# A change to a kernel

A Trainium2 kernel in Tile for eight cores. Each change is traced through the code before it is run; then its result is given, and at the end why.

## The inputs

From the reference program:

~~~python
kernel_name = 'mk_decoder_postln_d1_seqx_r4_33bc7c'
~~~

The reference program's inputs, by name, type and shape, before any split over the cores:

~~~text
x: bfloat16 [16, 256, 256]
ctx_2048: bfloat16 [16, 77, 512]
L0_attn_Wqkv: bfloat16 [256, 768]
L0_attn_Wproj: bfloat16 [256, 256]
L0_attn_bproj: bfloat16 [256]
L0_xattn_w_qkv: bfloat16 [768, 256]
L0_xattn_w_proj: bfloat16 [256, 256]
L0_xattn_b_proj: bfloat16 [256]
L0_ffn_router_w: bfloat16 [8, 256]
L0_ffn_router_b: bfloat16 [8]
L0_ffn_gate_w: bfloat16 [8, 1024, 256]
L0_ffn_up_w: bfloat16 [8, 1024, 256]
L0_ffn_down_w: bfloat16 [8, 256, 1024]
~~~

## The kernel

This version passes the check below.

~~~python
import contextlib
import concourse.bass as bass
import concourse.tile as tile
from concourse import mybir
from concourse.libnrt import PhysicalAddress, get_dma_mask_from_physical, logical_to_physical_core_id
FP32 = mybir.dt.float32
BF16 = mybir.dt.bfloat16
U32 = mybir.dt.uint32
AF = mybir.ActivationFunctionType
ALU = mybir.AluOpType
AX = mybir.AxisListType
B = 2
N = 256
C = 256
H = 16
D = 16
NC = 77
T = 4
E = 8
F = 1024
CAP = 96
MAIN = 64
REM = 32
EPS = 1e-5
NEG = -1e30
GROUPS = [list(range(8))]
def input_shard_spec():
    all8 = ("core_a", "core_b", "hbm")
    return {
        "x": (all8, None, None),
        "ctx_2048": (all8, None, None),
        "L0_ffn_gate_w": (all8, None, None),
        "L0_ffn_up_w": (all8, None, None),
        "L0_ffn_down_w": (all8, None, None),
    }
def first_bits(mask, n):
    out = 0
    for _ in range(n):
        low = mask & -mask
        assert low, "too few engines"
        out |= low
        mask ^= low
    return out
def bc(ap, pos, n):
    v = ap.unsqueeze(pos)
    shape = list(v.shape)
    shape[pos] = n
    return v.to_broadcast(shape)
def kernel(tc, ins, outs):
    nc = tc.nc
    ins = {k: v[tuple(slice(None) for _ in v.shape)] for k, v in ins.items()}
    x, ctx = ins["x"], ins["ctx_2048"]
    out = outs[0][:, :, :]
    wqkv, wproj, bproj = ins["L0_attn_Wqkv"], ins["L0_attn_Wproj"], ins["L0_attn_bproj"]
    wqkv2, wproj2, bproj2 = ins["L0_xattn_w_qkv"], ins["L0_xattn_w_proj"], ins["L0_xattn_b_proj"]
    rw, rb = ins["L0_ffn_router_w"], ins["L0_ffn_router_b"]
    gw, uw, dw = ins["L0_ffn_gate_w"], ins["L0_ffn_up_w"], ins["L0_ffn_down_w"]
    with contextlib.ExitStack() as ctxs, tc.sbuf_pool(name="sb", bufs=1) as sb, tc.psum_pool(name="ps", bufs=1) as ps, \
         tc.manual_schedule(engines={mybir.EngineType.PE, mybir.EngineType.Activation}):
        def tl(name, shape, dt=BF16, tag=None, bufs=1):
            return sb.tile(shape, dt, name=name, tag=tag or name, bufs=bufs)
        def bank(tag, shape, dt=FP32):
            return ps.tile(shape, dt, name=tag, tag=tag, bufs={"sc": 2, "av": 2, "m": 2}[tag])
        queue = []
        now = [0]
        def later(n, fn):
            queue.append((now[0] + n, len(queue), fn))
        def tick():
            now[0] += 1
            while True:
                due = [q for q in queue if q[0] <= now[0]]
                if not due:
                    return
                q = min(due, key=lambda q: q[:2])
                queue.remove(q)
                q[2]()
        def flush():
            while queue:
                tick()
        x_sb = [tl(f"x_sb{b}", [128, 2, C]) for b in range(B)]
        w_qkv = tl("w_qkv", [128, 2, 768])
        nc.sync.dma_start(x_sb[0][:], x[0].rearrange("(u p) c -> p u c", p=128))
        nc.scalar.dma_start(w_qkv[:], wqkv.rearrange("(k p) c -> p k c", p=128))
        nc.sync.dma_start(x_sb[1][:], x[1].rearrange("(u p) c -> p u c", p=128))
        raw = tl("raw", [128, 6144])
        gw_n = raw[:, 0:2048].rearrange("p (k c) -> p k c", c=C)
        uw_n = raw[:, 2048:4096].rearrange("p (k c) -> p k c", c=C)
        dw_n = raw[:, 4096:6144].rearrange("p (k c) -> p k c", c=F)
        nc.sync.dma_start(gw_n, gw.rearrange("e (k p) c -> p (e k) c", p=128))
        nc.scalar.dma_start(uw_n, uw.rearrange("e (k p) c -> p (e k) c", p=128))
        nc.sync.dma_start(dw_n, dw.rearrange("e (k p) c -> p (e k) c", p=128))
        w_proj = tl("w_proj", [128, 2, C])
        nc.scalar.dma_start(w_proj[:], wproj.rearrange("(k p) c -> p k c", p=128))
        bp_bc = tl("bp_bc", [128, C])
        nc.sync.dma_start(bp_bc[:], bproj.partition_broadcast(128))
        w2_n = tl("w2_n", [128, 6, C])
        nc.sync.dma_start(w2_n[:], wqkv2.rearrange("(k p) c -> p k c", p=128))
        ctx_sb = tl("ctx_sb", [NC, B, 512])
        nc.sync.dma_start(ctx_sb[:], ctx.rearrange("b m c -> m b c"))
        wp2_n = tl("wp2_n", [128, 2, C])
        nc.sync.dma_start(wp2_n[:], wproj2.rearrange("(k p) c -> p k c", p=128))
        bp2_bc = tl("bp2_bc", [128, C])
        nc.sync.dma_start(bp2_bc[:], bproj2.partition_broadcast(128))
        rw_n = tl("rw_n", [E, C])
        nc.sync.dma_start(rw_n[:], rw)
        rb_n = tl("rb_n", [1, E])
        nc.sync.dma_start(rb_n[:], rb.unsqueeze(0))
        ones = tl("ones", [128, 128])
        nc.vector.memset(ones[:], 1.0)
        warm = bank("av", [128, 512])
        for _ in range(20):
            nc.tensor.matmul(warm[:, 0:128], ones[:], ones[:], start=True, stop=True)
        ident = tl("ident", [128, 128])
        nc.gpsimd.affine_select(out=ident[:], in_=ones[:], pattern=[[-1, 128]], compare_op=ALU.is_equal,
                                fill=0.0, base=0, channel_multiplier=1)
        hmask = tl("hmask", [128, 8, 64])
        nc.gpsimd.memset(hmask[:], 1.0)
        nc.gpsimd.affine_select(out=hmask[:], in_=hmask[:], pattern=[[-16, 8], [0, 64]], compare_op=ALU.is_ge,
                                fill=0.0, base=0, channel_multiplier=1)
        nc.gpsimd.affine_select(out=hmask[:], in_=hmask[:], pattern=[[16, 8], [0, 64]], compare_op=ALU.is_ge,
                                fill=0.0, base=15, channel_multiplier=-1)
        identf = tl("identf", [128, 128], FP32)
        nc.gpsimd.tensor_copy(identf[:], ident[:])
        neghalf = tl("neghalf", [128, 1], FP32)
        nc.gpsimd.memset(neghalf[:], -0.5)
        KS = [0, 56, 120, 176]
        band = tl("band", [80, 4, 64])
        nc.gpsimd.memset(band[:], 0.0)
        for j in range(4):
            off = KS[j] - 64 * j
            nc.gpsimd.affine_select(out=band[:, j, :], in_=band[:, j, :], pattern=[[1, 64]], compare_op=ALU.is_ge,
                                    fill=NEG, base=8 - off, channel_multiplier=-1)
            nc.gpsimd.affine_select(out=band[:, j, :], in_=band[:, j, :], pattern=[[-1, 64]], compare_op=ALU.is_ge,
                                    fill=NEG, base=8 + off, channel_multiplier=1)
        v1 = [tl(f"v1{b}", [80, 4, H, 17]) for b in range(B)]
        v2 = [tl(f"v2{b}", [128, 2, H, 17]) for b in range(B)]
        ve = tl("ve", [NC, B, H, 17])
        for t_ in (v1[0], v1[1], v2[0], v2[1], ve):
            nc.gpsimd.memset(t_[:].rearrange("p a h e -> p (a h) e")[:, :, 16:17], 1.0)
        upper = tl("upper", [128, 128])
        nc.gpsimd.affine_select(out=upper[:], in_=ones[:], pattern=[[1, 128]], compare_op=ALU.is_gt,
                                fill=0.0, base=0, channel_multiplier=-1)
        iota_e = tl("iota_e", [128, E], FP32)
        nc.gpsimd.iota(iota_e[:], pattern=[[1, E]], base=0, channel_multiplier=0, allow_small_or_imprecise_dtypes=True)
        iota_s = tl("iota_s", [128, CAP])
        nc.gpsimd.iota(iota_s[:], pattern=[[1, CAP]], base=1, channel_multiplier=0, allow_small_or_imprecise_dtypes=True)
        x1b = [tl(f"x1b{b}", [128, 2, C], FP32) for b in range(B)]
        x1h = [tl(f"x1h{b}", [128, 2, C]) for b in range(B)]
        x2h = [tl(f"x2h{b}", [128, 2, C], tag=f"x1h{b}") for b in range(B)]
        x2l = [tl(f"x2l{b}", [128, 2, C]) for b in range(B)]
        w_gu = tl("w_gu", [128, E, 4096])
        early = tl("early", [128, E * 2048], tag="w_dn")
        w_mine = tl("w_mine", [128, 6144])
        w2T = tl("w2T", [128, 2, 768])
        wp2T = tl("wp2T", [128, 2, C])
        rwT = tl("rwT", [128, 2, E], FP32)
        keT = tl("keT", [128, 2, B, NC])
        def ln_stats(src):
            st = tl("st", [128, 6], FP32, bufs=4)
            nc.vector.bn_stats(st[:], src)
            mv = tl("mv", [128, 2], FP32, bufs=4)
            nc.vector.bn_aggr(mv[:], st[:])
            rs = tl("rs", [128, 1], FP32, bufs=4)
            nc.vector.tensor_scalar_add(rs[:], mv[:, 1:2], EPS)
            nc.gpsimd.tensor_tensor(rs[:], rs[:], neghalf[:], op=ALU.pow)
            return mv[:, 0:1], rs[:]
        def normalise(eng, dst, src, mr):
            eng.tensor_scalar(dst, src, mr[0], mr[1], op0=ALU.subtract, op1=ALU.mult)
        def broadcast(dst, src):
            with tc.collective(replica_groups=GROUPS, shared_outs=[dst], sems=1) as cc:
                (recv,) = cc.sems
                inc = cc.remote_dma_broadcast_einops(dst, src, remote_sem=recv, repeat="R p f -> S p R f")
                cc.wait_inc(recv, inc, acquire=[dst])
        def to_rank0(cc, sem, dst, src):
            for arm in tc.SwitchCoreId([mybir.EngineType.Pool]):
                rank = arm.logical % 8
                root = logical_to_physical_core_id(arm.logical - rank, arm.node_id_4)
                pa = PhysicalAddress.from_phys(root, node_id=arm.node_id_4)
                mask = first_bits(get_dma_mask_from_physical(int(arm) % 128, root), 8)
                cc.remote_dma(dst[:, rank], src, remote_sem=sem, pid=pa.pnc, routing_id=pa.rid, dma_engine_mask=mask)
                if rank == 0:
                    cc.wait_inc(sem, 64, acquire=[dst])
        weight_tiles = {}
        def weights():
            for wi, wn in enumerate((gw_n, uw_n)):
                for k in range(2):
                    pt = bank("m", [128, 1024], BF16)
                    for f in range(8):
                        nc.tensor.transpose(pt[:, f * 128:(f + 1) * 128], wn[:, f, k * 128:(k + 1) * 128], ident[:])
                    dst = w_mine[:, wi * 2048 + k * 1024: wi * 2048 + (k + 1) * 1024]
                    (nc.scalar.copy if k else nc.vector.tensor_copy)(dst, pt[:])
                    yield
            broadcast(w_gu[:], w_mine[:, 0:4096])
            for g in range(2):
                pt = bank("m", [128, 1024], BF16)
                for f4 in range(4):
                    f = g * 4 + f4
                    for k in range(2):
                        nc.tensor.transpose(pt[:, f4 * 256 + k * 128: f4 * 256 + (k + 1) * 128],
                                            dw_n[:, k, f * 128:(f + 1) * 128], ident[:])
                dst = w_mine[:, 4096 + g * 1024: 4096 + (g + 1) * 1024]
                (nc.scalar.copy if g else nc.vector.tensor_copy)(dst, pt[:])
                yield
            w_dn = weight_tiles["dn"] = tl("w_dn", [128, E, 2048])
            broadcast(w_dn[:], w_mine[:, 4096:6144])
            yield
        def setup2():
            for b in range(B):
                nc.gpsimd.tensor_copy(ve[:, b, :, 0:16], ctx_sb[:, b, 256:512].rearrange("m (h d) -> m h d", d=16))
            for k in range(2):
                pt = bank("m", [128, 1024], BF16)
                for m in range(6):
                    nc.tensor.transpose(pt[:, m * 128:(m + 1) * 128], w2_n[:, m, k * 128:(k + 1) * 128], ident[:])
                (nc.scalar.copy if k else nc.vector.tensor_copy)(w2T[:, k, :], pt[:, 0:768])
                yield
            pt = bank("m", [128, 1024], BF16)
            for k in range(2):
                for m in range(2):
                    nc.tensor.transpose(pt[:, k * 256 + m * 128:k * 256 + (m + 1) * 128], wp2_n[:, m, k * 128:(k + 1) * 128], ident[:])
                nc.tensor.transpose(pt[:, 512 + k * 8:512 + k * 8 + 8], rw_n[:, k * 128:(k + 1) * 128], ident[0:E, 0:E])
            nc.vector.tensor_copy(wp2T[:].rearrange("p k c -> p (k c)"), pt[:, 0:512])
            nc.vector.tensor_copy(rwT[:].rearrange("p k c -> p (k c)"), pt[:, 512:528])
            yield
            pt = bank("m", [128, 1024], BF16)
            for a in range(2):
                for b in range(B):
                    o = (a * 2 + b) * 128
                    nc.tensor.transpose(pt[:, o:o + NC], ctx_sb[:, b, a * 128:(a + 1) * 128], ident[0:NC, 0:NC])
            ptv = pt[:, 0:512].rearrange("p (a b m) -> p a b m", a=2, b=2)[:, :, :, 0:NC]
            nc.vector.tensor_copy(keT[:], ptv)
            yield
        def to_T(src):
            xT = tl("xT", [128, 2, 256], bufs=2)
            pt = bank("m", [128, 2, 2, 128], BF16)
            for k in range(2):
                for u in range(2):
                    nc.tensor.transpose(pt[:, k, u, :], src[:, u, k * 128:(k + 1) * 128], ident[:])
            nc.vector.tensor_copy(xT[:], pt[:].rearrange("p k u t -> p k (u t)"))
            return xT
        def project_q(xT, w):
            q = tl("q", [128, 2, 256], bufs=2)
            pq = bank("m", [128, 2, 256])
            for a in range(2):
                for k in range(2):
                    nc.tensor.matmul(pq[:, a, :], w[:, k, a * 128:(a + 1) * 128], xT[:, k, :], start=k == 0, stop=k == 1)
            nc.scalar.copy(q[:], pq[:])
            return q
        def per_head(q, b, late=None):
            qm_t = tl("qm", [128, 4096]) if b == 0 else late if late is not None else tl("qm1", [128, 6144], tag="raw")
            qm = qm_t[:, 0:4096].rearrange("p (a h q) -> p a h q", a=2, h=8)
            for a in range(2):
                nc.vector.tensor_mul(qm[:, a].rearrange("p h (r q) -> p h r q", r=4),
                                     bc(q[:, a, :].rearrange("p (r q) -> p r q", r=4), 1, 8), bc(hmask[:], 2, 4))
            return qm
        def project_k(xT, w):
            kT = tl("kT", [128, 2, 256], bufs=2)
            pq = bank("m", [128, 2, 256])
            for a in range(2):
                for k in range(2):
                    nc.tensor.matmul(pq[:, a, :], w[:, k, 256 + a * 128:256 + (a + 1) * 128], xT[:, k, :], start=k == 0, stop=k == 1)
            nc.scalar.copy(kT[:], pq[:])
            return kT
        def attn_tail(av, w, resid, done):
            avv = av[:, 0:H * 17].rearrange("p (h e) -> p h e", e=17)
            rc = tl("rc", [128, H], FP32, bufs=4)
            nc.vector.reciprocal(rc[:], avv[:, :, 16])
            ao = tl("ao", [128, H, 16], bufs=2)
            nc.vector.tensor_mul(ao[:], avv[:, :, 0:16], bc(rc[:], 2, 16))
            def step2():
                pt = bank("m", [128, 2, 128], BF16)
                for k in range(2):
                    nc.tensor.transpose(pt[:, k, :], ao[:].rearrange("p h d -> p (h d)")[:, k * 128:(k + 1) * 128], ident[:])
                aoT = tl("aoT", [128, 2, 128], bufs=2)
                (nc.vector.tensor_copy if w is wp2T else nc.scalar.copy)(aoT[:], pt[:])
                def step3():
                    pp = bank("m", [128, C])
                    for k in range(2):
                        nc.tensor.matmul(pp[:], aoT[:, k, :], w[:, k, :], start=k == 0, stop=k == 1)
                    y = tl("y", [128, C], FP32, bufs=2)
                    nc.vector.tensor_add(y[:], pp[:], resid)
                    done(y, ln_stats(y[:]))
                later(1, step3)
            later(1, step2)
        def p1_proj(b, st):
            for u in range(2):
                nc.gpsimd.tensor_add(x1b[b][:, u, :], x_sb[b][:, u, :], bp_bc[:])
            xT = to_T(x_sb[b])
            yield
            q = project_q(xT, w_qkv)
            if b:
                st["q_all"] = q
            else:
                st["q"] = per_head(q, b)
            yield
            st["k"] = project_k(xT, w_qkv)
            yield
            for jp in range(2):
                pv = bank("m", [128, 2, 256])
                for j2 in range(2):
                    c0 = KS[jp * 2 + j2]
                    for k in range(2):
                        nc.tensor.matmul(pv[0:80, j2, :], xT[:, k, c0:c0 + 80], w_qkv[:, k, 512:768], start=k == 0, stop=k == 1)
                (nc.vector.tensor_copy if jp else nc.scalar.copy)(
                    v1[b][:, 2 * jp:2 * jp + 2, :, 0:16], pv[0:80].rearrange("p j (h d) -> p j h d", d=16))
                yield
        def p1_attn(b, st):
            qT, kT = st["q"], st["k"]
            for jp in range(2):
                cell = {}
                for blk in range(2):
                    sc = bank("sc", [128, 2, 8, 64])
                    for j2 in range(2):
                        j = jp * 2 + j2
                        nc.tensor.matmul(sc[0:80, j2], kT[:, blk, KS[j]:KS[j] + 80], qT[:, blk, :, 64 * j:64 * j + 64],
                                         start=True, stop=False)
                        nc.tensor.matmul(sc[0:80, j2], ident[0:80, 0:80], bc(band[:, j, :], 1, 8), start=False, stop=True)
                    pT = tl("pT", [128, 1024], bufs=3)
                    pv = pT[0:80].rearrange("p (j h q) -> p j h q", j=2, h=8)
                    nc.scalar.activation(pv, sc[0:80], AF.Exp, scale=0.25)
                    def do_av(blk=blk, pv=pv, jp=jp, cell=cell):
                        if blk == 0:
                            cell["av"] = bank("av", [128, 512])
                        av = cell["av"]
                        for h8 in range(8):
                            h = blk * 8 + h8
                            for j2 in range(2):
                                nc.tensor.matmul(av[64 * j2:64 * j2 + 64, h * 17:(h + 1) * 17], pv[:, j2, h8, :],
                                                 v1[b][:, jp * 2 + j2, h, :], start=True, stop=True, tile_position=(0, 64 * j2))
                        if blk == 1:
                            def done(y, mr, u=jp):
                                normalise(nc.vector, x1h[b][:, u, :], y[:], mr)
                                normalise(nc.vector, x1b[b][:, u, :], y[:], mr)
                                nc.gpsimd.tensor_add(x1b[b][:, u, :], x1b[b][:, u, :], bp2_bc[:])
                            attn_tail(av, w_proj, x1b[b][:, jp, :], done)
                    later(2, do_av)
                    tick()
                    yield
        def p2_proj(b, st):
            x1T = to_T(x1h[b])
            yield
            st["q"] = per_head(project_q(x1T, w2T), b)
            yield
            st["k"] = project_k(x1T, w2T)
            yield
            pv = bank("m", [128, 2, 256])
            for u in range(2):
                for k in range(2):
                    nc.tensor.matmul(pv[:, u, :], x1T[:, k, u * 128:(u + 1) * 128], w2T[:, k, 512:768], start=k == 0, stop=k == 1)
            nc.vector.tensor_copy(v2[b][:, :, :, 0:16], pv[:].rearrange("p u (h d) -> p u h d", d=16))
            yield
        def p2_attn(b, st):
            qT, kT = st["q"], st["k"]
            cell = {}
            first = [True, True]
            for kb in range(3):
                kp = NC if kb == 0 else 128
                for blk in range(2):
                    for hh in range(2):
                        sc = bank("sc", [128, 4, 256])
                        lhs = keT[:, blk, b, :] if kb == 0 else kT[:, blk, (kb - 1) * 128:kb * 128]
                        for h2 in range(2):
                            h0 = hh * 4 + h2 * 2
                            nc.tensor.matmul(sc[0:kp, 2 * h2:2 * h2 + 2, :], lhs, qT[:, blk, h0:h0 + 2, :], start=True, stop=True)
                        pT = tl("pT", [128, 1024], bufs=3)
                        nc.scalar.activation(pT[0:kp], sc[0:kp].rearrange("p h q -> p (h q)"), AF.Exp, scale=0.25)
                        def do_av(kb=kb, kp=kp, blk=blk, hh=hh, pT=pT):
                            if not cell:
                                cell["av"] = [bank("av", [128, 512]) for _ in range(2)]
                            for h4 in range(4):
                                h = blk * 8 + hh * 4 + h4
                                vv = ve[:, b, h, :] if kb == 0 else v2[b][:, kb - 1, h, :]
                                for u in range(2):
                                    o = h4 * 256 + u * 128
                                    nc.tensor.matmul(cell["av"][u][:, h * 17:(h + 1) * 17], pT[0:kp, o:o + 128], vv,
                                                     start=first[u], stop=kb == 2, skip_group_check=True)
                                    first[u] = False
                            if kb == 2 and blk == 1 and hh == 1:
                                for u in range(2):
                                    def done(y, mr, u=u):
                                        x2f = tl("x2f", [128, C], FP32, bufs=2)
                                        st["x2f", u] = x2f
                                        normalise(nc.vector, x2f[:], y[:], mr)
                                        nc.gpsimd.tensor_copy(x2h[b][:, u, :], x2f[:])
                                        nc.gpsimd.tensor_sub(x2l[b][:, u, :], x2f[:], x2h[b][:, u, :])
                                    attn_tail(cell["av"][u], wp2T, x1b[b][:, u, :], done)
                        later(2, do_av)
                        tick()
                        yield
        def route(b, st):
            pt = bank("m", [128, 2, 2, 128])
            for u in range(2):
                for k in range(2):
                    nc.tensor.transpose(pt[:, u, k, :], s2[b]["x2f", u][:, k * 128:(k + 1) * 128], identf[:])
            x2T = tl("x2T", [128, 2, 2, 128], FP32)
            (nc.scalar.copy if b else nc.vector.tensor_copy)(x2T[:], pt[:])
            yield
            lgp = bank("m", [128, 2, E])
            for u in range(2):
                nc.tensor.matmul(lgp[:, u, :], ones[0:1, :], rb_n[:], start=True, stop=False)
                for k in range(2):
                    nc.tensor.matmul(lgp[:, u, :], x2T[:, u, k, :], rwT[:, k, :], start=False, stop=k == 1)
            m8 = tl("m8", [128, 2, 8], FP32)
            i8 = tl("i8", [128, 2, 8], U32)
            for u in range(2):
                nc.vector.max(m8[:, u, :], lgp[:, u, :])
                nc.vector.max_index(i8[:, u, :], m8[:, u, :], lgp[:, u, :])
            oh = tl("oh", [128, 2, 2, E], FP32)
            nc.vector.tensor_tensor(oh[:], bc(bc(iota_e[:], 1, 2), 1, 2), bc(i8[:, :, 0:2], 3, E), op=ALU.is_equal)
            oh1, oh2 = oh[:, :, 0, :], oh[:, :, 1, :]
            A = tl("A", [128, 2, E])
            nc.vector.tensor_add(A[:], oh1, oh2)
            yield
            pos = bank("m", [128, 2, E])
            nc.tensor.matmul(pos[:], upper[:], A[:], start=True, stop=False, skip_group_check=True)
            nc.tensor.matmul(pos[:, 1, :], ones[:], A[:, 0, :], start=False, stop=True, skip_group_check=True)
            posm = tl("posm", [128, 2, E])
            nc.vector.scalar_tensor_tensor(posm[:], pos[:], 1.0, A[:], op0=ALU.add, op1=ALU.mult)
            P_t = tl("P_t", [128, 2, 768], tag="w_qkv")
            Pm = P_t[:, :, 0:512].rearrange("p u (e s) -> p u e s", e=E)
            Pr = P_t[:, :, 512:768].rearrange("p u (e s) -> p u e s", e=E)
            for u in range(2):
                nc.vector.tensor_tensor(Pm[:, u], bc(iota_s[:, 0:MAIN], 1, E), bc(posm[:, u, :], 2, MAIN), op=ALU.is_equal)
                nc.vector.tensor_tensor(Pr[:, u], bc(iota_s[:, MAIN:CAP], 1, E), bc(posm[:, u, :], 2, REM), op=ALU.is_equal)
            d = tl("d", [128, 2], FP32)
            nc.gpsimd.tensor_sub(d[:], m8[:, :, 0], m8[:, :, 1])
            th = tl("th", [128, 2], FP32)
            nc.scalar.activation(th[:], d[:], AF.Tanh, scale=0.5)
            gate = tl("gate", [128, 2, E], FP32)
            nc.gpsimd.tensor_sub(gate[:], oh1, oh2)
            nc.gpsimd.tensor_mul(gate[:], gate[:], bc(th[:], 2, E))
            nc.gpsimd.tensor_add(gate[:], gate[:], A[:])
            gateb = tl("gateb", [128, 2, E])
            nc.gpsimd.tensor_scalar_mul(gateb[:], gate[:], 0.5)
            G_t = tl("G_t", [128, 6, C], tag="w2_n")
            G_v = G_t[:].rearrange("p a c -> p (a c)").rearrange("p (u f) -> p u f", u=2)
            Gm = G_v[:, :, 0:512].rearrange("p u (e s) -> p u e s", e=E)
            Gr = G_v[:, :, 512:768].rearrange("p u (e s) -> p u e s", e=E)
            for u in range(2):
                nc.gpsimd.tensor_mul(Gm[:, u], Pm[:, u], bc(gateb[:, u, :], 2, MAIN))
                nc.gpsimd.tensor_mul(Gr[:, u], Pr[:, u], bc(gateb[:, u, :], 2, REM))
            st["G"] = Gm, Gr
            yield
            xg = tl("xg", [128, 2, E, CAP], bufs=2)
            st["xg"] = xg
            for P, n, s0 in ((Pm, MAIN, 0), (Pr, REM, MAIN)):
                for k in range(2):
                    px = bank("m", [128, E, n])
                    for u in range(2):
                        nc.tensor.matmul(px[:], x2h[b][:, u, k * 128:(k + 1) * 128], P[:, u].rearrange("p e s -> p (e s)"),
                                         start=u == 0, stop=u == 1)
                    (nc.vector.tensor_copy if k else nc.scalar.copy)(xg[:, k, :, s0:s0 + n], px[:])
                    yield
        def weights_T(b, st):
            Gm, Gr = st["G"]
            WT_t = tl("WT", [128, 2, 768], tag="WT" if b else "w2T")
            WT = WT_t[:].rearrange("p a c -> p (a c)").rearrange("p (a c) -> p a c", c=256)
            st["WT"] = WT
            for c in range(6):
                pt = bank("m", [128, 256], BF16)
                for u in range(2):
                    src = Gm[:, u, 2 * c:2 * c + 2, :] if c < 4 else Gr[:, u, 4 * (c - 4):4 * (c - 4) + 4, :]
                    nc.tensor.transpose(pt[:, u * 128:(u + 1) * 128], src.rearrange("p e s -> p (e s)"), ident[:])
                (nc.scalar.copy if b else nc.vector.tensor_copy)(WT[:, c, :], pt[:])
                yield
        def ffn(b, st):
            xg = st["xg"]
            cell = {}
            hts = {}
            def scatter(c, ysb, last):
                if not cell:
                    acc = cell["acc"] = bank("av", [128, 2, C])
                    for s, src in enumerate((x2h[b], x2l[b])):
                        nc.tensor.matmul(acc[:].rearrange("p u c -> p (u c)"), ident[:], src[:].rearrange("p u c -> p (u c)"),
                                         start=s == 0, stop=False, skip_group_check=True)
                for u in range(2):
                    nc.tensor.matmul(cell["acc"][:, u, :], st["WT"][:, c, u * 128:(u + 1) * 128], ysb[:],
                                     start=False, stop=last, skip_group_check=True)
            def down(c):
                es = [2 * c, 2 * c + 1] if c < 4 else range(4 * (c - 4), 4 * (c - 4) + 4)
                s0, n = (0, MAIN) if c < 4 else (MAIN, REM)
                yp = bank("m", [128, C])
                for f in range(8):
                    for q, e in enumerate(es):
                        nc.tensor.matmul(yp[n * q:n * q + n, :], hts[e][:, f, s0:s0 + n],
                                         weight_tiles["dn"][:, e, f * 256:(f + 1) * 256],
                                         start=f == 0, stop=f == 7, tile_position=(0, n * q), skip_group_check=True)
                ysb = tl("ysb", [128, C], bufs=2)
                nc.scalar.copy(ysb[:], yp[:])
                later(1, lambda: scatter(c, ysb, c == 5))
            for e in range(E):
                hT = tl("hT", [128, 8, CAP], bufs=6)
                hts[e] = hT
                for f2 in range(2):
                    gu = bank("sc", [128, 2, 512])
                    guv = gu[:, :, 0:4 * CAP].rearrange("p w (q s) -> p w q s", q=4)
                    for w in range(2):
                        for q in range(4):
                            f = f2 * 4 + q
                            for k in range(2):
                                o = w * 2048 + k * 1024 + f * 128
                                nc.tensor.matmul(guv[:, w, q, :], w_gu[:, e, o:o + 128], xg[:, k, e, :], start=k == 0, stop=k == 1)
                    sg = tl("sg", [128, 4, CAP], bufs=2)
                    nc.scalar.activation(sg[:], guv[:, 0], AF.Silu)
                    nc.vector.tensor_mul(hT[:, 4 * f2:4 * f2 + 4, :], sg[:], guv[:, 1])
                    if f2 == 1 and e % 2:
                        later(2, lambda c=e // 2: down(c))
                    if f2 == 1 and e % 4 == 3:
                        later(3, lambda c=4 + e // 4: down(c))
                    tick()
                    yield
            st["cell"] = cell
        def landing(b, st):
            ev_t = tl(f"every{b}", [128, 6144], tag="raw" if b == 0 else "w_mine")
            st["ev"] = ev = ev_t[:, 0:16 * C].rearrange("p (r f) -> p r f", r=8)
            nc.gpsimd.memset(ev, 0.0)
        def finish(b, st):
            acc = st["cell"]["acc"]
            res = tl("res", [128, 2, C], tag=f"x_sb{b}")
            for u in range(2):
                mr = ln_stats(acc[:, u, :])
                normalise(nc.vector, res[:, u, :], acc[:, u, :], mr)
            ev = st["ev"]
            to_rank0(home, home.sems[b], ev, res[:].rearrange("p t c -> p (t c)"))
            ov = out.rearrange("(r b) (u p) c -> b u p r c", b=2, p=128)
            ev4 = ev.rearrange("p r (t c) -> p r t c", c=C)
            for u in range(2):
                (nc.scalar if b and u else nc.sync).dma_start(ov[b, u], ev4[:, :, u, :])
            yield
        s1, s2, s3 = [{}, {}], [{}, {}], [{}, {}]
        def idle(n):
            for _ in range(n):
                yield
        def take(g, n):
            for _ in range(n):
                next(g)
                yield
        def pairs(g):
            for _ in g:
                next(g, None)
                yield
        def chain(*gs):
            for g in gs:
                yield from g
        def interleave(main, side, per=1):
            for _ in main:
                for _ in range(per):
                    next(side, None)
            for _ in side:
                pass
        def run(g, ticks=False):
            for _ in g:
                if ticks:
                    tick()
        run(p1_proj(0, s1[0]))
        wt = weights()
        interleave(p1_attn(0, s1[0]), take(wt, 4))
        run(p1_proj(1, s1[1]), ticks=True)
        s1[1]["q"] = per_head(s1[1]["q_all"], 1, early)
        a1 = p1_attn(1, s1[1])
        interleave(a1, chain(setup2(), wt), 2)
        run(p2_proj(0, s2[0]))
        interleave(p2_attn(0, s2[0]), chain(idle(8), p2_proj(1, s2[1])))
        r0, r1 = route(0, s3[0]), route(1, s3[1])
        interleave(p2_attn(1, s2[1]), chain(idle(6), take(r0, 3)))
        dummy = tl("dummy", [128, 1], FP32)
        nc.scalar.activation(dummy[:], neghalf[:], AF.Silu)
        run(r0)
        w0, w1 = weights_T(0, s3[0]), weights_T(1, s3[1])
        for b in range(B):
            landing(b, s3[b])
        home = ctxs.enter_context(tc.collective(replica_groups=GROUPS, shared_outs=[s3[0]["ev"], s3[1]["ev"]], sems=2))
        interleave(ffn(0, s3[0]), chain(idle(3), pairs(w0), idle(2), take(r1, 2), idle(1), take(r1, 1), idle(1), pairs(r1)))
        interleave(ffn(1, s3[1]), chain(pairs(w1), idle(2), finish(0, s3[0])))
        flush()
        run(finish(1, s3[1]))
        ctxs.close()
~~~

## The check

Each version is built for the chip and then run in the instruction-level simulator with its race detector on. The run must end, and the outputs must be finite and agree with the reference within bounds. A version can fail by a data race, a semaphore race, a deadlock, NaN or inf, wrong values, a read of memory that it has not written, or a refusal by the build. The simulator fills memory that was never written with NaN and refuses most reads of bytes that still belong to an earlier tile. Tile gives a tile its slot at its first write; tiles of one tag take their slots in the order in which the code first writes them, while other ready work may be reordered; a deadlock over slots is found when the kernel is built.

## Change 1, to the kernel above

~~~diff
--- before.py
+++ after.py
@@ -23,6 +23,7 @@
 REM = 32
 EPS = 1e-5
 NEG = -1e30
+RC_MIN, RC_MAX = 1e-25, 1e25
 GROUPS = [list(range(8))]
 def input_shard_spec():
     all8 = ("core_a", "core_b", "hbm")
@@ -132,7 +133,7 @@
                                     fill=NEG, base=8 - off, channel_multiplier=-1)
             nc.gpsimd.affine_select(out=band[:, j, :], in_=band[:, j, :], pattern=[[-1, 64]], compare_op=ALU.is_ge,
                                     fill=NEG, base=8 + off, channel_multiplier=1)
-        v1 = [tl(f"v1{b}", [80, 4, H, 17]) for b in range(B)]
+        v1 = [tl(f"v1{b}", [128, 4, H, 17]) for b in range(B)]
         v2 = [tl(f"v2{b}", [128, 2, H, 17]) for b in range(B)]
         ve = tl("ve", [NC, B, H, 17])
         for t_ in (v1[0], v1[1], v2[0], v2[1], ve):
@@ -229,8 +230,8 @@
             ptv = pt[:, 0:512].rearrange("p (a b m) -> p a b m", a=2, b=2)[:, :, :, 0:NC]
             nc.vector.tensor_copy(keT[:], ptv)
             yield
-        def to_T(src):
-            xT = tl("xT", [128, 2, 256], bufs=2)
+        def to_T(src, xT=None):
+            xT = xT or tl("xT", [128, 2, 256], bufs=2)
             pt = bank("m", [128, 2, 2, 128], BF16)
             for k in range(2):
                 for u in range(2):
@@ -252,20 +253,22 @@
                 nc.vector.tensor_mul(qm[:, a].rearrange("p h (r q) -> p h r q", r=4),
                                      bc(q[:, a, :].rearrange("p (r q) -> p r q", r=4), 1, 8), bc(hmask[:], 2, 4))
             return qm
-        def project_k(xT, w):
-            kT = tl("kT", [128, 2, 256], bufs=2)
+        def project_k(xT, w, kT=None):
+            kT = kT or tl("kT", [128, 2, 256], bufs=2)
             pq = bank("m", [128, 2, 256])
             for a in range(2):
                 for k in range(2):
                     nc.tensor.matmul(pq[:, a, :], w[:, k, 256 + a * 128:256 + (a + 1) * 128], xT[:, k, :], start=k == 0, stop=k == 1)
             nc.scalar.copy(kT[:], pq[:])
             return kT
-        def attn_tail(av, w, resid, done):
+        rcs = [tl(f"rcs{b}", [128, 4, H], FP32) for b in range(B)]
+        def attn_tail(av, rc, w, resid, done):
             avv = av[:, 0:H * 17].rearrange("p (h e) -> p h e", e=17)
-            rc = tl("rc", [128, H], FP32, bufs=4)
-            nc.vector.reciprocal(rc[:], avv[:, :, 16])
+            nc.vector.reciprocal(rc, avv[:, :, 16])
             ao = tl("ao", [128, H, 16], bufs=2)
-            nc.vector.tensor_mul(ao[:], avv[:, :, 0:16], bc(rc[:], 2, 16))
+            nc.vector.tensor_mul(ao[:], avv[:, :, 0:16], bc(rc, 2, 16))
+            tail_rest(ao, w, resid, done, later)
+        def tail_rest(ao, w, resid, done, lag):
             def step2():
                 pt = bank("m", [128, 2, 128], BF16)
                 for k in range(2):
@@ -279,8 +282,20 @@
                     y = tl("y", [128, C], FP32, bufs=2)
                     nc.vector.tensor_add(y[:], pp[:], resid)
                     done(y, ln_stats(y[:]))
-                later(1, step3)
-            later(1, step2)
+                lag(1, step3)
+            lag(1, step2)
+        x2f = [[None, None], [None, None]]
+        def x1_done(b, u, dst, y, mr):
+            normalise(nc.vector, dst[:, u, :], y[:], mr)
+            normalise(nc.vector, x1b[b][:, u, :], y[:], mr)
+            nc.gpsimd.tensor_add(x1b[b][:, u, :], x1b[b][:, u, :], bp2_bc[:])
+        def x2_done(b, u, y, mr):
+            if x2f[b][u] is None:
+                x2f[b][u] = tl("x2f", [128, C], FP32, bufs=2)
+            f = x2f[b][u]
+            normalise(nc.vector, f[:], y[:], mr)
+            nc.gpsimd.tensor_copy(x2h[b][:, u, :], f[:])
+            nc.gpsimd.tensor_sub(x2l[b][:, u, :], f[:], x2h[b][:, u, :])
         def p1_proj(b, st):
             for u in range(2):
                 nc.gpsimd.tensor_add(x1b[b][:, u, :], x_sb[b][:, u, :], bp_bc[:])
@@ -301,7 +316,7 @@
                     for k in range(2):
                         nc.tensor.matmul(pv[0:80, j2, :], xT[:, k, c0:c0 + 80], w_qkv[:, k, 512:768], start=k == 0, stop=k == 1)
                 (nc.vector.tensor_copy if jp else nc.scalar.copy)(
-                    v1[b][:, 2 * jp:2 * jp + 2, :, 0:16], pv[0:80].rearrange("p j (h d) -> p j h d", d=16))
+                    v1[b][0:80, 2 * jp:2 * jp + 2, :, 0:16], pv[0:80].rearrange("p j (h d) -> p j h d", d=16))
                 yield
         def p1_attn(b, st):
             qT, kT = st["q"], st["k"]
@@ -325,13 +340,9 @@
                             h = blk * 8 + h8
                             for j2 in range(2):
                                 nc.tensor.matmul(av[64 * j2:64 * j2 + 64, h * 17:(h + 1) * 17], pv[:, j2, h8, :],
-                                                 v1[b][:, jp * 2 + j2, h, :], start=True, stop=True, tile_position=(0, 64 * j2))
+                                                 v1[b][0:80, jp * 2 + j2, h, :], start=True, stop=True, tile_position=(0, 64 * j2))
                         if blk == 1:
-                            def done(y, mr, u=jp):
-                                normalise(nc.vector, x1h[b][:, u, :], y[:], mr)
-                                normalise(nc.vector, x1b[b][:, u, :], y[:], mr)
-                                nc.gpsimd.tensor_add(x1b[b][:, u, :], x1b[b][:, u, :], bp2_bc[:])
-                            attn_tail(av, w_proj, x1b[b][:, jp, :], done)
+                            attn_tail(av, rcs[b][:, jp, :], w_proj, x1b[b][:, jp, :], lambda y, mr, u=jp: x1_done(b, u, x1h[b], y, mr))
                     later(2, do_av)
                     tick()
                     yield
@@ -376,21 +387,98 @@
                                     first[u] = False
                             if kb == 2 and blk == 1 and hh == 1:
                                 for u in range(2):
-                                    def done(y, mr, u=u):
-                                        x2f = tl("x2f", [128, C], FP32, bufs=2)
-                                        st["x2f", u] = x2f
-                                        normalise(nc.vector, x2f[:], y[:], mr)
-                                        nc.gpsimd.tensor_copy(x2h[b][:, u, :], x2f[:])
-                                        nc.gpsimd.tensor_sub(x2l[b][:, u, :], x2f[:], x2h[b][:, u, :])
-                                    attn_tail(cell["av"][u], wp2T, x1b[b][:, u, :], done)
+                                    attn_tail(cell["av"][u], rcs[b][:, 2 + u, :], wp2T, x1b[b][:, u, :], lambda y, mr, u=u: x2_done(b, u, y, mr))
                         later(2, do_av)
                         tick()
                         yield
+        def guard(b):
+            rc = rcs[b][:].rearrange("p a h -> p (a h)")
+            ge = tl("rc_ge", [128, 64], FP32)
+            nc.vector.tensor_scalar(ge[:], rc, RC_MIN, None, op0=ALU.is_ge)
+            ok = tl("rc_ok", [128, 64])
+            nc.vector.scalar_tensor_tensor(ok[:], rc, RC_MAX, ge[:], op0=ALU.is_le, op1=ALU.mult)
+            pk = bank("m", [128, 64])
+            nc.tensor.matmul(pk[0:1, :], ones[:, 0:1], ok[:], start=True, stop=True)
+            n_ok = tl("n_ok", [1, 1], mybir.dt.int32)
+            nc.vector.tensor_reduce(n_ok[:], pk[0:1, :], axis=AX.X, op=ALU.min)
+            yield
+            flag = nc.values_load(n_ok[0:1, 0:1], min_val=0, max_val=128)
+            with tc.If(flag < 128):
+                true_max(b)
+            yield
+        def true_max(b):
+            now_ = lambda n, fn: fn()
+            tag, bufs = ("pT", 3) if b else ("hT", 6)
+            width = {"pT": 1024, "hT": 768}[tag]
+            def scratch(name, cols, dt):
+                t = tl(name, [128, width // (2 if dt == FP32 else 1)], dt, tag=tag, bufs=bufs)
+                return t[:, 0:cols]
+            def heads(kT, qm, u, ctx, mask):
+                ao = tl("ao", [128, H, 16], bufs=2)
+                nk = 256 + (NC if ctx else 0)
+                chunks = [(0, 128), (128, 128)] + ([(256, NC)] if ctx else [])
+                for blk in range(2):
+                    with tc.For_i(0, 8) as h:
+                        sc = bank("sc", [128, 512])
+                        lhs = qm[:, blk, bass.ds(h, 1), u * 128:(u + 1) * 128].rearrange("p o q -> p (o q)")
+                        nc.tensor.matmul(sc[:, 0:256], lhs, kT[:, blk, :], start=True, stop=True)
+                        if ctx:
+                            nc.tensor.matmul(sc[:, 256:nk], lhs, keT[:, blk, b, :], start=True, stop=True)
+                        s_sb = scratch("s_sb", nk, FP32)
+                        if mask is None:
+                            nc.vector.tensor_copy(s_sb, sc[:, 0:nk])
+                        else:
+                            nc.vector.tensor_add(s_sb, sc[:, 0:nk], mask[:, u, :])
+                        mx = tl("mx", [128, 1], FP32)
+                        nc.vector.tensor_reduce(mx[:], s_sb, axis=AX.X, op=ALU.max)
+                        nc.vector.tensor_scalar_mul(mx[:], mx[:], -0.25)
+                        p_sb = scratch("p_sb", nk, BF16)
+                        nc.scalar.activation(p_sb, s_sb, AF.Exp, bias=mx[:], scale=0.25)
+                        pt = bank("m", [128, 3, 128], BF16)
+                        for i, (c0, n) in enumerate(chunks):
+                            nc.tensor.transpose(pt[0:n, i, :], p_sb[:, c0:c0 + n], ident[:])
+                        pT = scratch("p_T", 384, BF16).rearrange("p (i q) -> p i q", i=3)
+                        nc.vector.tensor_copy(pT[:, 0:2, :], pt[:, 0:2, :])
+                        if ctx:
+                            nc.vector.tensor_copy(pT[0:NC, 2, :], pt[0:NC, 2, :])
+                        ov = bank("m", [128, 17])
+                        for i, (c0, n) in enumerate(chunks):
+                            vs = v2[b][:, i] if i < 2 else ve[:, b]
+                            nc.tensor.matmul(ov[:], pT[0:n, i, :], vs[0:n, bass.ds(h + blk * 8, 1), :].rearrange("p o d -> p (o d)"),
+                                             start=i == 0, stop=i == len(chunks) - 1)
+                        ri = tl("ri", [128, 1], FP32)
+                        nc.vector.reciprocal(ri[:], ov[:, 16:17])
+                        nc.vector.tensor_scalar_mul(ao[:, bass.ds(h + blk * 8, 1), :].rearrange("p o d -> p (o d)"), ov[:, 0:16], ri[:])
+                return ao
+            def attention(src, w, w_out, ctx, mask, done):
+                to_T(src, xT)
+                qm = per_head(project_q(xT, w), 0)
+                project_k(xT, w, kT)
+                pv = bank("m", [128, 2, 256])
+                for u in range(2):
+                    for k in range(2):
+                        nc.tensor.matmul(pv[:, u, :], xT[:, k, u * 128:(u + 1) * 128], w[:, k, 512:768], start=k == 0, stop=k == 1)
+                nc.vector.tensor_copy(v2[b][:, :, :, 0:16], pv[:].rearrange("p u (h d) -> p u h d", d=16))
+                for u in range(2):
+                    ao = heads(kT, qm, u, ctx, mask)
+                    tail_rest(ao, w_out, x1b[b][:, u, :], lambda y, mr, u=u: done(u, y, mr), now_)
+            kT = tl("kT", [128, 2, 256], bufs=2)
+            xT = tl("xT", [128, 2, 256], bufs=2)
+            mask = tl("bandq", [128, 2, 256], FP32, tag="x2T")
+            nc.gpsimd.memset(mask[:], 0.0)
+            for u in range(2):
+                nc.gpsimd.affine_select(out=mask[:, u, :], in_=mask[:, u, :], pattern=[[1, 256]], compare_op=ALU.is_ge,
+                                        fill=NEG, base=8 - 128 * u, channel_multiplier=-1)
+                nc.gpsimd.affine_select(out=mask[:, u, :], in_=mask[:, u, :], pattern=[[-1, 256]], compare_op=ALU.is_ge,
+                                        fill=NEG, base=8 + 128 * u, channel_multiplier=1)
+                nc.gpsimd.tensor_add(x1b[b][:, u, :], x_sb[b][:, u, :], bp_bc[:])
+            attention(x_sb[b], w_qkv, w_proj, False, mask, lambda u, y, mr: x1_done(b, u, x2h[b], y, mr))
+            attention(x2h[b], w2T, wp2T, True, None, lambda u, y, mr: x2_done(b, u, y, mr))
         def route(b, st):
             pt = bank("m", [128, 2, 2, 128])
             for u in range(2):
                 for k in range(2):
-                    nc.tensor.transpose(pt[:, u, k, :], s2[b]["x2f", u][:, k * 128:(k + 1) * 128], identf[:])
+                    nc.tensor.transpose(pt[:, u, k, :], x2f[b][u][:, k * 128:(k + 1) * 128], identf[:])
             x2T = tl("x2T", [128, 2, 2, 128], FP32)
             (nc.scalar.copy if b else nc.vector.tensor_copy)(x2T[:], pt[:])
             yield
@@ -410,22 +498,30 @@
             A = tl("A", [128, 2, E])
             nc.vector.tensor_add(A[:], oh1, oh2)
             yield
-            pos = bank("m", [128, 2, E])
-            nc.tensor.matmul(pos[:], upper[:], A[:], start=True, stop=False, skip_group_check=True)
+            pos_t = bank("m", [128, 4, E])
+            pos = pos_t[:, 0:2, :]
+            nc.tensor.matmul(pos, upper[:], A[:], start=True, stop=False, skip_group_check=True)
             nc.tensor.matmul(pos[:, 1, :], ones[:], A[:, 0, :], start=False, stop=True, skip_group_check=True)
-            posm = tl("posm", [128, 2, E])
-            nc.vector.scalar_tensor_tensor(posm[:], pos[:], 1.0, A[:], op0=ALU.add, op1=ALU.mult)
-            P_t = tl("P_t", [128, 2, 768], tag="w_qkv")
-            Pm = P_t[:, :, 0:512].rearrange("p u (e s) -> p u e s", e=E)
-            Pr = P_t[:, :, 512:768].rearrange("p u (e s) -> p u e s", e=E)
+            for u in range(2):
+                nc.tensor.matmul(pos_t[0:1, 2, :], ones[:, 0:1], A[:, u, :], start=u == 0, stop=u == 1, skip_group_check=True)
+            posm = tl("posm", [128, 2, E], bufs=2)
+            nc.vector.scalar_tensor_tensor(posm[:], pos, 1.0, A[:], op0=ALU.add, op1=ALU.mult)
+            Pm_t = tl("Pm_t", [128, 4, H, 17], tag="v10")
+            Pr_t = tl("Pr_t", [128, 4, H, 17], tag="v11")
+            Pm = Pm_t[:].rearrange("p a h d -> p (a h d)")[:, 0:1024].rearrange("p (u e s) -> p u e s", u=2, e=E)
+            Pr = Pr_t[:].rearrange("p a h d -> p (a h d)")[:, 0:512].rearrange("p (u e s) -> p u e s", u=2, e=E)
             for u in range(2):
                 nc.vector.tensor_tensor(Pm[:, u], bc(iota_s[:, 0:MAIN], 1, E), bc(posm[:, u, :], 2, MAIN), op=ALU.is_equal)
                 nc.vector.tensor_tensor(Pr[:, u], bc(iota_s[:, MAIN:CAP], 1, E), bc(posm[:, u, :], 2, REM), op=ALU.is_equal)
+            cnt = tl("cnt", [1, E + 1], mybir.dt.int32, bufs=2)
+            nc.vector.tensor_copy(cnt[:, 0:E], pos_t[0:1, 2, :])
+            nc.vector.tensor_reduce(cnt[:, E:E + 1], pos_t[0:1, 2, :], axis=AX.X, op=ALU.max)
+            st["cnt"], st["posm"] = cnt, posm
             d = tl("d", [128, 2], FP32)
             nc.gpsimd.tensor_sub(d[:], m8[:, :, 0], m8[:, :, 1])
             th = tl("th", [128, 2], FP32)
             nc.scalar.activation(th[:], d[:], AF.Tanh, scale=0.5)
-            gate = tl("gate", [128, 2, E], FP32)
+            gate = st["gate"] = tl("gate", [128, 2, E], FP32, bufs=2)
             nc.gpsimd.tensor_sub(gate[:], oh1, oh2)
             nc.gpsimd.tensor_mul(gate[:], gate[:], bc(th[:], 2, E))
             nc.gpsimd.tensor_add(gate[:], gate[:], A[:])
@@ -452,15 +548,20 @@
                     yield
         def weights_T(b, st):
             Gm, Gr = st["G"]
-            WT_t = tl("WT", [128, 2, 768], tag="WT" if b else "w2T")
-            WT = WT_t[:].rearrange("p a c -> p (a c)").rearrange("p (a c) -> p a c", c=256)
-            st["WT"] = WT
+            if b:
+                WT_t = tl("WT", [128, 6, 256])
+                WTc = [WT_t[:, c, :] for c in range(6)]
+            else:
+                WTm = tl("WTm", [128, 4, 256], tag="x1b0")
+                WTr = tl("WTr", [128, 2, 256], tag="xT", bufs=2)
+                WTc = [WTm[:, c, :] for c in range(4)] + [WTr[:, c, :] for c in range(2)]
+            st["WT"] = WTc
             for c in range(6):
                 pt = bank("m", [128, 256], BF16)
                 for u in range(2):
                     src = Gm[:, u, 2 * c:2 * c + 2, :] if c < 4 else Gr[:, u, 4 * (c - 4):4 * (c - 4) + 4, :]
                     nc.tensor.transpose(pt[:, u * 128:(u + 1) * 128], src.rearrange("p e s -> p (e s)"), ident[:])
-                (nc.scalar.copy if b else nc.vector.tensor_copy)(WT[:, c, :], pt[:])
+                (nc.scalar.copy if b else nc.vector.tensor_copy)(WTc[c], pt[:])
                 yield
         def ffn(b, st):
             xg = st["xg"]
@@ -473,7 +574,7 @@
                         nc.tensor.matmul(acc[:].rearrange("p u c -> p (u c)"), ident[:], src[:].rearrange("p u c -> p (u c)"),
                                          start=s == 0, stop=False, skip_group_check=True)
                 for u in range(2):
-                    nc.tensor.matmul(cell["acc"][:, u, :], st["WT"][:, c, u * 128:(u + 1) * 128], ysb[:],
+                    nc.tensor.matmul(cell["acc"][:, u, :], st["WT"][c][:, u * 128:(u + 1) * 128], ysb[:],
                                      start=False, stop=last, skip_group_check=True)
             def down(c):
                 es = [2 * c, 2 * c + 1] if c < 4 else range(4 * (c - 4), 4 * (c - 4) + 4)
@@ -487,7 +588,45 @@
                 ysb = tl("ysb", [128, C], bufs=2)
                 nc.scalar.copy(ysb[:], yp[:])
                 later(1, lambda: scatter(c, ysb, c == 5))
+            def overflow():
+                most = nc.values_load(st["cnt"][0:1, E:E + 1], min_val=0, max_val=N)
+                with tc.If(most > CAP):
+                    xT = to_T(x2h[b])
+                    with tc.For_i(0, E) as e:
+                        n = nc.values_load(st["cnt"][0:1, bass.ds(e, 1)], min_val=0, max_val=N)
+                        with tc.If(n > CAP):
+                            hO_t = tl("hO", [128, 4096], tag="qm")
+                            hO = hO_t[:, 0:2048].rearrange("p (f t) -> p f t", f=8)
+                            for f2 in range(4):
+                                gu = bank("sc", [128, 2, 2, 256])
+                                for w in range(2):
+                                    for q in range(2):
+                                        for k in range(2):
+                                            o = w * 2048 + k * 1024 + (f2 * 2 + q) * 128
+                                            nc.tensor.matmul(gu[:, w, q, :], w_gu[:, bass.ds(e, 1), o:o + 128].rearrange("p o f -> p (o f)"),
+                                                             xT[:, k, :], start=k == 0, stop=k == 1)
+                                sg = tl("sgO", [128, 1024], tag="pT", bufs=3)
+                                sv = sg[:, 0:512].rearrange("p (q t) -> p q t", q=2)
+                                nc.scalar.activation(sv, gu[:, 0], AF.Silu)
+                                nc.vector.tensor_mul(hO[:, 2 * f2:2 * f2 + 2, :], sv, gu[:, 1])
+                            for u in range(2):
+                                yp = bank("m", [128, C])
+                                for f in range(8):
+                                    nc.tensor.matmul(yp[:], hO[:, f, u * 128:(u + 1) * 128],
+                                                     weight_tiles["dn"][:, bass.ds(e, 1), f * 256:(f + 1) * 256].rearrange("p o c -> p (o c)"),
+                                                     start=f == 0, stop=f == 7)
+                                yo = tl("yO", [128, 1024], tag="pT", bufs=3)
+                                nc.scalar.copy(yo[:, 0:C], yp[:])
+                                go = tl("go", [128, 1], FP32)
+                                nc.vector.tensor_scalar(go[:], st["posm"][:, u, bass.ds(e, 1)], float(CAP), 0.5, op0=ALU.is_gt, op1=ALU.mult)
+                                nc.vector.tensor_mul(go[:], go[:], st["gate"][:, u, bass.ds(e, 1)])
+                                dg = tl("dg", [128, 1024], tag="pT", bufs=3)
+                                nc.vector.tensor_scalar_mul(dg[:, 0:128], ident[:], go[:])
+                                nc.tensor.matmul(cell["acc"][:, u, :], dg[:, 0:128], yo[:, 0:C], start=False, stop=False,
+                                                 skip_group_check=True)
             for e in range(E):
+                if e == 6:
+                    overflow()
                 hT = tl("hT", [128, 8, CAP], bufs=6)
                 hts[e] = hT
                 for f2 in range(2):
@@ -560,8 +699,9 @@
         interleave(a1, chain(setup2(), wt), 2)
         run(p2_proj(0, s2[0]))
         interleave(p2_attn(0, s2[0]), chain(idle(8), p2_proj(1, s2[1])))
+        g0, g1 = guard(0), guard(1)
         r0, r1 = route(0, s3[0]), route(1, s3[1])
-        interleave(p2_attn(1, s2[1]), chain(idle(6), take(r0, 3)))
+        interleave(p2_attn(1, s2[1]), chain(idle(5), take(g0, 2), take(r0, 3)))
         dummy = tl("dummy", [128, 1], FP32)
         nc.scalar.activation(dummy[:], neghalf[:], AF.Silu)
         run(r0)
@@ -569,7 +709,7 @@
         for b in range(B):
             landing(b, s3[b])
         home = ctxs.enter_context(tc.collective(replica_groups=GROUPS, shared_outs=[s3[0]["ev"], s3[1]["ev"]], sems=2))
-        interleave(ffn(0, s3[0]), chain(idle(3), pairs(w0), idle(2), take(r1, 2), idle(1), take(r1, 1), idle(1), pairs(r1)))
+        interleave(ffn(0, s3[0]), chain(idle(3), pairs(w0), idle(1), take(g1, 2), take(r1, 2), idle(1), take(r1, 1), idle(1), pairs(r1)))
         interleave(ffn(1, s3[1]), chain(pairs(w1), idle(2), finish(0, s3[0])))
         flush()
         run(finish(1, s3[1]))
~~~

### Trace

1. Hunks in order.
 - Constants: `RC_MIN`, `RC_MAX`.
 - `v1` goes to 128 partitions.
 - `to_T` and `project_k` accept a given tile.
 - `rc` becomes `rcs{b}` [128,4,16] FP32. `attn_tail` is split into `attn_tail` and `tail_rest`. `x2f` moves to a table, with `x1_done` and `x2_done`.
 - `v1` writes and reads are cut to `[0:80]`.
 - `guard` is new (tags rc_ge, rc_ok, n_ok, bank m). `true_max` is new, under `tc.If` (tags pT or hT, kT, xT, q, qm, x2T, ao, aoT, y, st, mv, rs, mx, ri; banks sc, m).
 - `route`: `pos_t` [128,4,8]; `Pm_t`/`Pr_t` in tags v10/v11; cnt, posm and gate with two buffers.
 - `weights_T(0)` moves to tags x1b0 and xT.
 - `overflow` at e == 6 uses xT, qm, pT, go, sc, m and acc.
 - The side chains gain `take(g0, 2)` and `take(g1, 2)`.

2. Are `x2f[0]` and `rcs[0]` complete before `guard(0)`? The last `do_av` of `p2_attn(0)` is queued with `later(2, do_av)`, and one tick follows at once. In `p2_attn(1)`, step 1 runs it, step 2 runs `step2`, and step 3 runs `step3` and `x2_done`. The side chain idles through steps 1 to 5, so the guard's two parts come at steps 6 and 7 and route at 8 to 10. All four rows of `rcs[0]` are written: jp 0 and 1 by phase one, and `2 + u` by phase two.

3. The same for b = 1. Steps 1 to 3 of `ffn(0)` finish the tails of `p2_attn(1)`. The side chain is idle for 3 steps, then `pairs(w0)` 4 to 6, idle 7, guard 8 and 9, route 10 and 11, idle 12, route 13, idle 14, `pairs(r1)` 15 and 16. Route yields 7 times: 3 plus two pairs. The chain ends exactly with the 16 main steps, before `ffn(1)`.

4. Guard arithmetic. `ge` and `ok` cover 64 columns of 128 rows. `nc.tensor.matmul(pk[0:1, :], ones[:, 0:1], ok[:], start=True, stop=True)` sums 128 ones per column, which is exact. The minimum, 128, goes to int32 in SBUF. `flag < 128` is then false unless a reciprocal leaves 1e-25..1e25. No integer accumulation takes place; `min` and `max` are selections. The PSUM read is by VectorE, which is legal.

5. Which slots does `true_max(0)` need while `p2_attn(1)` is in flight? Two pT tiles are pending at step 7 (their `do_av` is two ticks behind), and three pT slots could block. The code chooses `("pT", 3) if b else ("hT", 6)`, and hT is unused until `ffn`. For b = 1 hT is live and pT is free. Widths: hT is 768 BF16 or 384 FP32 columns, and nk = 256 + 77 = 333 fits. The two av banks stay with `p2_attn(1)`, and `true_max` uses only sc and m. The sc tiles have their exponentials issued already.

6. Do the weights survive? `true_max(1)` reads `w_qkv` and `w2T`. P_t used to sit on w_qkv and WT(0) on w2T; both have moved. `x_sb1` is overwritten only by `res` in `finish`, later. `keT`, `ve`, `bp_bc` and `wp2T` have no second tenant. `v2[b]` keeps its ones column, since only `0:16` is rewritten.

7. New tenants. `Pm_t` is 4*16*17 = 1088 columns and uses 1024; `Pr_t` uses 512. v10 and v11 were last read in phase one's `do_av`, which the ticks of `p2_attn(0)` have completed. `WTm` is 2048 B, the size of x1b0, and x1b[0] is last touched in `true_max(0)`, before step 4 of `ffn(0)`. `WTr` is 1024 B in xT with two slots: it holds one until scatter 5, which comes at step 3 of `ffn(1)`. Guard 1's xT and the overflow's xT take the other in turn. No circular wait on xT appears.

8. kT has two slots: `p2_attn(1)` holds one, the other belonged to `p2_attn(0)`, whose scores are all issued. qm of b = 0 is likewise finished. `bandq` matches x2T (2048 B).

9. Is the PSUM bit use in `pos_t` safe? `pos` is finished by its second matmul before the count group's `start=u == 0` clears the bank's bits. The Trainium skill's page "PSUM — Partial Sum Buffer" says that the clear leaves data intact. Nothing adds to `pos` afterwards, and u = 1 adds to the column just set. Counts are at most 256, within `max_val=N`. One tensor holds all of it, so VectorE's reads and TensorE's writes are ordered.

10. Does `cell["acc"]` exist at e == 6? `down(0)` is queued at step 4, runs at step 5, and its scatter runs at step 6. `overflow` stands at the start of step 13. Its matmuls use `start=False` in columns whose bits are set, and c = 5 closes later. The gate is `0.5 * gate` for `posm > 96`, matching `gateb`; BF16 rounding of posm near 256 does not cross 96. `sc` holds [2,2,256] FP32 = 4096 B, two banks, one per w.

11. Space. PSUM: sc 4, av 2, m 2 banks, unchanged. SBUF before, at 32 B granularity, sums to about 211232 B; the large parts are w_gu 65536, w_dn 32768, raw and w_mine 24576, hT 9216, qm 8192, pT 6144 and xg 6144. Growth: rcs 512 less rc 256, rc_ge 256, rc_ok 128, n_ok 32, mx/ri/go 96, cnt 128, posm 32, gate 64 = 992. That gives 212224 against about 208 KiB (about 212,800), so about 600 B remain. The usable 208 KiB is the figure of the page "SBUF — State Buffer". It fits, narrowly.

12. Can the conditional blocks hang across cores? The overflow of `ffn(1)` stands after `finish(0)`, where rank 0's Pool waits for 64. The other ranks' sends do not depend on that wait of rank 0, so the wait ends. How the builder treats `tc.If` inside the open `home` collective is not shown. The `For_i` loops with `bass.ds` operands must at least build; their shapes collapse to [128,128], [n,17], [128,16] and [128,256], all consistent.

13. Legality of small operands. `go`, `mx` and `ri` are [128,1] FP32 scalars. `mask` plus sc is one PSUM and one SBUF input. Narrow ScalarE and VectorE outputs go to SBUF. `x1b` and `v1` accesses start at partition 0.

14. Weighing. No certain fault was found. The riskiest new access is `true_max` running amid `p2_attn(1)`; the line `tag, bufs = ("pT", 3) if b else ("hT", 6)` closes its slot question. Remaining doubt: the margin of about 600 B, and the building of loops and conditionals under manual scheduling. The forecast is that it passes.

Verdict before the run: it passes the check (chance of passing: 73 in 100).

### Result

The version passed the check.

## Why change 1 passed

A near version deadlocked:

~~~text
concourse.bass_interp.DeadlockException: Deadlock detected!
Tile every0_1623 (needed by I-1624, InstMemset from kernel.py::652) is waiting for a slot of tag 'raw' of pool 'sb' (bufs=1); all of that tag's slots are held by qm1_846.
Tile kT_1085 (needed by I-1051, BassTileConditionalBlock from kernel.py::406) is waiting for a slot of tag 'kT' (without tag= or offset=, a tile's tag is its name) of pool 'sb' (bufs=2); only 1 of that tag's slots is held (by kT_862), but this control-flow block can't start until as many are free as its body uses.
If the tiles on a line above must be live at the same time, raise bufs= for their tag or give some of them another tag.
[cut]
~~~

From that version to this one:

~~~diff
--- before.py
+++ after.py
@@ -231,6 +231,6 @@
             nc.vector.tensor_copy(keT[:], ptv)
             yield
-        def to_T(src):
-            xT = tl("xT", [128, 2, 256], bufs=2)
+        def to_T(src, xT=None):
+            xT = xT or tl("xT", [128, 2, 256], bufs=2)
             pt = bank("m", [128, 2, 2, 128], BF16)
             for k in range(2):
@@ -254,6 +254,6 @@
                                      bc(q[:, a, :].rearrange("p (r q) -> p r q", r=4), 1, 8), bc(hmask[:], 2, 4))
             return qm
-        def project_k(xT, w):
-            kT = tl("kT", [128, 2, 256], bufs=2)
+        def project_k(xT, w, kT=None):
+            kT = kT or tl("kT", [128, 2, 256], bufs=2)
             pq = bank("m", [128, 2, 256])
             for a in range(2):
@@ -452,7 +452,7 @@
                 return ao
             def attention(src, w, w_out, ctx, mask, done):
-                xT = to_T(src)
+                to_T(src, xT)
                 qm = per_head(project_q(xT, w), 0)
-                kT = project_k(xT, w)
+                project_k(xT, w, kT)
                 pv = bank("m", [128, 2, 256])
                 for u in range(2):
@@ -463,4 +463,6 @@
                     ao = heads(kT, qm, u, ctx, mask)
                     tail_rest(ao, w_out, x1b[b][:, u, :], lambda y, mr, u=u: done(u, y, mr), now_)
+            kT = tl("kT", [128, 2, 256], bufs=2)
+            xT = tl("xT", [128, 2, 256], bufs=2)
             mask = tl("bandq", [128, 2, 256], FP32, tag="x2T")
             nc.gpsimd.memset(mask[:], 0.0)
~~~

The most fragile place is `true_max(0)`, recorded at step 7 of `p2_attn(1)`. That attention still holds one of the two `kT` slots: with `lhs = keT[:, blk, b, :] if kb == 0 else kT[...]` it reads its `kT` from step 5 to step 12. PE is under `tc.manual_schedule`, so steps 8 to 12 stand behind the conditional block in PE order.

The deciding rule comes from the message: a "control-flow block can't start until as many are free as its body uses". The body calls `attention` twice. In the near version each call ran `kT = project_k(xT, w)` and made a new `kT`, so the body took two slots. Only one was free. `kT_862`, likely that of `p2_attn(1)`, could be released only by matmuls behind the block. `qm1_846`, tied to the same attention, then kept `raw` from `every0_1623`.

The passing version creates one tile before both calls, `kT = tl("kT", [128, 2, 256], bufs=2)`, and passes it in by `project_k(xT, w, kT)`. The body then needs one slot, and one is free. For `xT` the same hoist looks needed in guard 1, where `WTr` holds one of two slots; not run.

On a chip. No chip run of this version is shown, and a pass in the simulator leaves that open.

The trace in hindsight. The forecast was right; step 8 decided it, but incompletely. It found one `kT` slot held and one free, without counting how many the block's body takes or stating that all must be free before it starts. Step 7 did the like for `xT`.

Step 5: "Two pT tiles are pending at step 7" is false. `later(2, do_av)` precedes `tick()`, so step 6's `do_av` runs in step 7's tick and one tile is pending; `hT` remains the needed choice for a body with three scratch tiles.

Step 12: "rank 0's Pool waits for 64" is false. `cc.wait_inc` holds no engine by default; later accesses to `ev` wait.

Step 14: that the line `tag, bufs = ("pT", 3) if b else ("hT", 6)` "closes its slot question" is false. The near version has that line too and deadlocked on `kT`; the hoisted `kT` is what closed the question.

Step 11's 211232 and 992 are right on a recount. The pass settles the doubts about space and about building the loops and conditionals.

To carry over. When a conditional block is placed among work recorded in fixed engine order, count for each shared tag the slots that its whole body takes and compare them with those free at its start. A slot held by an instruction behind the block cannot become free first.
